# A change to a kernel

A Trainium2 kernel in Tile for eight cores. Each change is traced through the code before it is run; then its result is given, and at the end why.

## The inputs

From the reference program:

~~~python
kernel_name = 'mk_xattn_ffn_d2_seqx_r8_916309'
~~~

The reference program's inputs, by name, type and shape, before any split over the cores:

~~~text
x: bfloat16 [32, 64, 128]
ctx_1024: bfloat16 [32, 64, 128]
L0_xattn_Wq: bfloat16 [128, 128]
L0_xattn_bq: bfloat16 [128]
L0_xattn_Wk: bfloat16 [128, 128]
L0_xattn_bk: bfloat16 [128]
L0_xattn_Wv: bfloat16 [128, 128]
L0_xattn_bv: bfloat16 [128]
L0_xattn_Wo: bfloat16 [128, 128]
L0_xattn_bo: bfloat16 [128]
L0_ffn_w_gate: bfloat16 [128, 8]
L0_ffn_w_g: bfloat16 [8, 128, 176]
L0_ffn_w_u: bfloat16 [8, 128, 176]
L0_ffn_w_d: bfloat16 [8, 176, 128]
L1_xattn_Wq: bfloat16 [128, 128]
L1_xattn_bq: bfloat16 [128]
L1_xattn_Wk: bfloat16 [128, 128]
L1_xattn_bk: bfloat16 [128]
L1_xattn_Wv: bfloat16 [128, 128]
L1_xattn_bv: bfloat16 [128]
L1_xattn_Wo: bfloat16 [128, 128]
L1_xattn_bo: bfloat16 [128]
L1_ffn_gate_w: bfloat16 [128, 8]
L1_ffn_W1: bfloat16 [8, 128, 512]
L1_ffn_b1: bfloat16 [8, 512]
L1_ffn_W2: bfloat16 [8, 512, 128]
L1_ffn_b2: bfloat16 [8, 128]
~~~

## The kernel

This version passes the check below.

~~~python
import contextlib
import numpy as np
import concourse.bass as bass
from concourse import mybir
ACT = mybir.ActivationFunctionType
ALU = mybir.AluOpType
AX = mybir.AxisListType
BF = mybir.dt.bfloat16
F16 = mybir.dt.float16
F32 = mybir.dt.float32
U32 = mybir.dt.uint32
EPS = 1e-5
def input_shard_spec():
    eight = ("core_a", "core_b", "hbm")
    return {"x": (eight, None, None), "ctx_1024": (eight, None, None)}
def _consts():
    p = np.arange(128)
    ident = np.eye(128, dtype=np.float16)
    mv = np.zeros((128, 2, 32), np.float16)
    for i in range(2):
        for c in range(32):
            mv[:, i, c] = (c // 8) == 2 * i + p // 64
    m8 = np.zeros((128, 8), np.float16)
    for j in range(8):
        m8[:, j] = (p // 8) % 8 == j
    return np.ascontiguousarray(np.concatenate([ident, mv.reshape(128, 64), m8], axis=1))
def kernel(tc, ins, outs):
    nc = tc.nc
    c16_d = nc.inline_tensor(_consts(), name="c16")
    out = outs[0]
    NC0, NC1 = 11, 32
    RS8 = float(1.0 / np.sqrt(8.0))
    with contextlib.ExitStack() as es:
        cp = es.enter_context(tc.sbuf_pool(name="cp", bufs=1))
        wk = es.enter_context(tc.sbuf_pool(name="wk", bufs=2))
        hp_ = es.enter_context(tc.sbuf_pool(name="hp", bufs=4))
        pres = es.enter_context(tc.psum_pool(name="pres", bufs=1))
        pools = [es.enter_context(tc.psum_pool(name=f"pst{t}", bufs=3)) for t in range(2)]
        def big(t, shape, dt, name):
            return pools[t].tile(shape, dt, name=name, tag=f"big{t}")
        wz = cp.tile([128, 256], BF, name="wz")
        nc.vector.memset(wz[:], 0.0)
        def warm(t, n):
            wm = big(t, [128, 256], F32, "wm")
            for _ in range(n):
                nc.tensor.matmul(wm[:], lhsT=wz[:, 0:128], rhs=wz[:], start=True, stop=True)
        epst = cp.tile([128, 1], F32, name="epst")
        nc.vector.memset(epst[:], EPS)
        x_sb = cp.tile([128, 2, 128], BF, name="x_sb")
        ctx_sb = cp.tile([128, 2, 128], BF, name="ctx_sb")
        c16 = cp.tile([128, 200], F16, name="c16t")
        wn = [cp.tile([128, 4, 128], BF, name=f"wn{l}") for l in range(2)]
        vec = [cp.tile([128, 3], BF, name=f"vec{l}") for l in range(2)]
        rows = [cp.tile([1, 128], BF, name=f"bo{l}") for l in range(2)]
        wgate = [cp.tile([128, 8], BF, name=f"wgate{l}") for l in range(2)]
        gbc = cp.tile([128, 8], BF, name="gbc")
        wg = cp.tile([128, 8, 176], BF, name="wg")
        wu = cp.tile([128, 8, 176], BF, name="wu")
        wd = cp.tile([128, NC0, 128], BF, name="wd")
        w1 = cp.tile([128, 8, 512], BF, name="w1")
        w1b = cp.tile([128, 8, 512], BF, name="w1b")
        w1e = cp.tile([128, 8, 512], BF, name="w1e")
        w2 = cp.tile([128, NC1, 128], BF, name="w2")
        b2s = cp.tile([128, 128], BF, name="b2s")
        nc.gpsimd.memset(b2s[:], 0.0)
        ones_row = cp.tile([1, 128], BF, name="ones_row")
        nc.gpsimd.memset(ones_row[:], 1.0)
        mhalf = cp.tile([128, 1], F32, name="mhalf")
        nc.gpsimd.memset(mhalf[:], -0.5)
        tokview = lambda a: a.rearrange("b s d -> (b s) d").rearrange("(t p) d -> p t d", p=128)
        ld = nc.sync.dma_start
        def ld_w(l, i, n):
            ld(out=wn[l][:, i, :], in_=ins[f"L{l}_xattn_{n}"][:, :])
        def ld_v(l, i, n):
            with nc.allow_non_contiguous_dma(reason="bias column"):
                ld(out=vec[l][:, i:i + 1], in_=ins[f"L{l}_xattn_{n}"].rearrange("(p o) -> p o", o=1))
        ld(out=c16[:], in_=c16_d[:, :])
        ld(out=x_sb[:], in_=tokview(ins["x"]))
        ld(out=ctx_sb[:], in_=tokview(ins["ctx_1024"]))
        ld_w(0, 0, "Wk")
        ld_w(0, 1, "Wq")
        ld_v(0, 0, "bk")
        ld_v(0, 1, "bq")
        ld_w(0, 2, "Wv")
        ld_w(0, 3, "Wo")
        ld_v(0, 2, "bv")
        ld(out=rows[0][:], in_=ins["L0_xattn_bo"].rearrange("(o d) -> o d", o=1))
        ld(out=wg[:], in_=ins["L0_ffn_w_g"].rearrange("e d m -> d e m"))
        ld(out=wgate[0][:], in_=ins["L0_ffn_w_gate"][:, :])
        ld(out=wu[:], in_=ins["L0_ffn_w_u"].rearrange("e d m -> d e m"))
        for i, n in enumerate(("Wk", "Wq", "Wv", "Wo")):
            ld_w(1, i, n)
        ld(out=wd[:], in_=ins["L0_ffn_w_d"].rearrange("e m d -> (e m) d").rearrange("(p c) d -> p c d", p=128))
        for i, n in enumerate(("bk", "bq", "bv")):
            ld_v(1, i, n)
        ld(out=rows[1][:], in_=ins["L1_xattn_bo"].rearrange("(o d) -> o d", o=1))
        W1 = ins["L1_ffn_W1"]
        for q in range(2):
            ld(out=w1[:, 4 * q:4 * q + 4, :], in_=W1[4 * q:4 * q + 4].rearrange("e d f -> d e f"))
            ld(out=w1b[:, 4 * q:4 * q + 4, :],
               in_=W1[4 * q:4 * q + 4, 127:128, :].rearrange("e o f -> o e f").to_broadcast([128, 4, 512]))
        ld(out=w1e[127:128, :, :], in_=ins["L1_ffn_b1"].rearrange("(o e) f -> o e f", o=1))
        ld(out=wgate[1][:], in_=ins["L1_ffn_gate_w"][:, :])
        ld(out=gbc[:], in_=ins["L1_ffn_gate_w"][127:128, :].to_broadcast([128, 8]))
        ld(out=b2s[0:128:16, :], in_=ins["L1_ffn_b2"][:, :])
        ld(out=w2[:], in_=ins["L1_ffn_W2"].rearrange("e m d -> (e m) d").rearrange("(p c) d -> p c d", p=128))
        ident = c16[:, 0:128]
        mv = c16[:, 128:192].rearrange("p (i c) -> p i c", i=2)
        m8 = cp.tile([128, 8, 64], F16, name="m8")
        nc.gpsimd.tensor_copy(out=m8[:], in_=c16[:, 192:200].unsqueeze(2).to_broadcast([128, 8, 64]))
        id32 = cp.tile([128, 128], F32, name="id32")
        nc.gpsimd.tensor_copy(out=id32[:], in_=ident)
        v4 = [cp.tile([128, 16, 2, 32], F16, name=f"v4_{l}") for l in range(2)]
        nc.gpsimd.memset(v4[0][:], 0.0)
        kb = [cp.tile([128, 4, 64], F16, name=f"kb{l}") for l in range(2)]
        k8 = [cp.tile([128, 4, 8, 64], F16, name=f"k8_{l}") for l in range(2)]
        wT = [cp.tile([128, 4, 128], BF, name=f"wT{l}") for l in range(2)]
        vecf = [cp.tile([128, 2], F32, name=f"vecf{l}") for l in range(2)]
        nc.vector.tensor_copy(out=vecf[0][:], in_=vec[0][:, 0:2])
        nc.gpsimd.tensor_copy(out=vecf[1][:], in_=vec[1][:, 0:2])
        xres = [pres.tile([128, 512], F32, name=f"xres{t}") for t in range(2)]
        def res(t):
            return xres[t][:, 0:128]
        def acc(t, lhsT, rhs, start=False):
            return nc.tensor.matmul(res(t), lhsT=lhsT, rhs=rhs, start=start, stop=True, skip_group_check=True)
        def layernorm(src, xn, ncol, mode):
            st = wk.tile([128, 6], F32, name="st")
            ag = wk.tile([128, 2], F32, name="ag")
            rstd = wk.tile([128, 1], F32, name="rstd")
            nc.vector.bn_stats(out=st[:], in_=src)
            yield
            nc.vector.bn_aggr(out=ag[:], in_=st[:])
            ve = wk.tile([128, 1], F32, name="ve")
            if mode == "A":
                nc.scalar.activation(out=ve[:], in_=ag[:, 1:2], func=ACT.Ln, bias=epst[:])
                nc.scalar.activation(out=rstd[:], in_=ve[:], func=ACT.Exp, scale=-0.5)
                yield
            else:
                yield
                nc.vector.tensor_scalar_add(out=ve[:], in0=ag[:, 1:2], scalar1=EPS)
                nc.gpsimd.tensor_tensor(out=rstd[:], in0=ve[:], in1=mhalf[:], op=ALU.pow)
                yield
            nc.vector.tensor_scalar(out=xn[:, 0:ncol], in0=src[:, 0:ncol], scalar1=ag[:, 0:1], scalar2=rstd[:],
                                    op0=ALU.subtract, op1=ALU.mult)
        def w_prep(l, t, a, eng):
            pw = big(t, [128, 2, 128], F32, "pw")
            for i in range(2):
                nc.tensor.matmul(pw[:, i, :], lhsT=wn[l][:, 2 * a + i, :], rhs=ident, start=True, stop=True)
            eng(out=wT[l][:, 2 * a:2 * a + 2, :], in_=pw[:])
        def k_prep(l, t):
            pk = big(t, [128, 256], F32, "pk")
            nc.tensor.matmul(pk[:], lhsT=wT[l][:, 0, :], rhs=ctxT[:], start=True, stop=True)
            nc.scalar.activation(out=kb[l][:], in_=pk[:].rearrange("p (b k) -> p b k", b=4), func=ACT.Identity,
                                 bias=vecf[l][:, 0:1])
        def k_mask(l, t):
            nc.vector.tensor_tensor(out=k8[l][:, 2 * t:2 * t + 2, :, :],
                                    in0=kb[l][:, 2 * t:2 * t + 2, :].unsqueeze(2).to_broadcast([128, 2, 8, 64]),
                                    in1=m8[:].unsqueeze(1).to_broadcast([128, 2, 8, 64]), op=ALU.mult)
        def v_prep(l, t, engs):
            pv = big(t, [128, 4, 128], F32, "pv")
            for b in range(4):
                for u in range(2):
                    nc.tensor.matmul(pv[64 * u:64 * u + 64, b, :], lhsT=ctxT[:, 64 * b:64 * b + 64], rhs=wT[l][:, 2, :],
                                     start=True, stop=True)
            for i in range(2):
                for u in range(2):
                    c = 8 * (2 * i + u)
                    eng = nc.scalar.copy if engs[2 * i + u] == "A" else nc.vector.tensor_copy
                    eng(out=v4[l][64 * u:64 * u + 64, :, i, c:c + 8],
                        in_=pv[64 * u:64 * u + 64].rearrange("p b (g c) -> p (b g) c", g=4)[:, :, c:c + 8])
        def attention(l, t, src, mode):
            xn = wk.tile([128, 128], F16, name="xn")
            yield from layernorm(src, xn, 128, mode)
            pt = big(t, [128, 128], F16, "pt")
            nc.tensor.transpose(pt[:], xn[:], ident)
            yield
            xnT = wk.tile([128, 128], F16, name="xnTa")
            nc.vector.tensor_copy(out=xnT[:], in_=pt[:])
            pq = big(t, [128, 128], F32, "pq")
            nc.tensor.matmul(pq[:], lhsT=wT[l][:, 1, :], rhs=xnT[:], start=True, stop=True)
            yield
            qT = wk.tile([128, 128], F16, name="qT")
            nc.vector.tensor_scalar_add(out=qT[:], in0=pq[:], scalar1=vecf[l][:, 1:2])
            yield
            nm = wk.tile([128, 2, 8], F16, name="nm")
            p = wk.tile([128, 8, 128], F16, name="p")
            Ss = []
            for G in range(2):
                S = big(t, [128, 8, 64], F32, "S")
                Ss.append(S)
                for b2 in range(2):
                    nc.tensor.matmul(S[64 * b2:64 * b2 + 64, :, :],
                                     lhsT=qT[64 * G:64 * G + 64, 64 * b2:64 * b2 + 64],
                                     rhs=k8[l][64 * G:64 * G + 64, 2 * t + b2, :, :], start=True, stop=True)
            def scores_t(G):
                ST = big(t, [128, 4, 128], F32, "ST")
                first = True
                for i in range(4):
                    for b2 in range(2):
                        nc.tensor.matmul(ST[:, i, 64 * b2:64 * b2 + 64],
                                         lhsT=k8[l][64 * G:64 * G + 64, 2 * t + b2, 2 * i:2 * i + 2, :],
                                         rhs=qT[64 * G:64 * G + 64, 64 * b2:64 * b2 + 64], start=first, stop=False,
                                         skip_group_check=True)
                        first = False
                return ST
            def sub_max(G, ST):
                for i in range(4):
                    for u in range(2):
                        c = 2 * i + u
                        nc.tensor.matmul(ST[64 * u:64 * u + 64, i, :], lhsT=nm[:, G, c:c + 1].to_broadcast([128, 64]),
                                         rhs=ident, start=False, stop=True, skip_group_check=True)
                nc.scalar.activation(out=p[:, 4 * G:4 * G + 4, :], in_=ST[:], func=ACT.Exp, scale=RS8)
            def pv(G, od):
                for g in (2 * G, 2 * G + 1):
                    for i in range(2):
                        h = 2 * g + i
                        nc.tensor.matmul(od[32 * g:32 * g + 32, 1, :], lhsT=mv[:, i, :], rhs=p[:, h, :], start=(i == 0),
                                         stop=(i == 1), skip_group_check=True)
                    for b2 in range(2):
                        for i in range(2):
                            h = 2 * g + i
                            nc.tensor.matmul(od[32 * g:32 * g + 32, 0, 64 * b2:64 * b2 + 64],
                                             lhsT=v4[l][:, 4 * (2 * t + b2) + g, i, :],
                                             rhs=p[:, h, 64 * b2:64 * b2 + 64], start=False, stop=(i == 1),
                                             skip_group_check=True)
            ST0 = scores_t(0)
            yield
            nc.vector.tensor_reduce(out=nm[:, 0, :], in_=Ss[0][:], axis=AX.X, op=ALU.max, negate=True)
            sub_max(0, ST0)
            ST1 = scores_t(1)
            yield
            nc.vector.tensor_reduce(out=nm[:, 1, :], in_=Ss[1][:], axis=AX.X, op=ALU.max, negate=True)
            sub_max(1, ST1)
            yield
            od = big(t, [128, 2, 128], F32, "od")
            pv(0, od)
            yield
            pv(1, od)
            lnd = wk.tile([128, 128], F32, name="lnd")
            rd = wk.tile([128, 128], F32, name="rd")
            nc.scalar.activation(out=lnd[:], in_=od[:, 1, :], func=ACT.Ln)
            nc.scalar.activation(out=rd[:], in_=lnd[:], func=ACT.Exp, scale=-1.0)
            yield
            oT = wk.tile([128, 128], F16, name="oT")
            nc.vector.tensor_tensor(out=oT[:], in0=od[:, 0, :], in1=rd[:], op=ALU.mult)
            acc(t, ones_row[:], rows[l][:])
            acc(t, vec[l][:, 2:3].to_broadcast([128, 128]), wT[l][:, 3, :])
            acc(t, oT[:], wT[l][:, 3, :])
            yield
        def top2(lg):
            mx = wk.tile([128, 8], F32, name="mx")
            nc.vector.max(out=mx[:], in_=lg[:])
            return mx
        def bias_mask(lg, mx):
            nb = wk.tile([128, 1], F32, name="nb")
            nc.vector.tensor_scalar(out=nb[:], in0=mx[:, 0:1], scalar1=mx[:, 1:2], scalar2=-0.5, op0=ALU.add, op1=ALU.mult)
            th = wk.tile([128, 8], F32, name="th")
            nc.scalar.activation(out=th[:], in_=lg[:], func=ACT.Tanh, bias=nb[:])
            hm = wk.tile([128, 8], F32, name="hm")
            nc.vector.tensor_scalar(out=hm[:], in0=lg[:], scalar1=mx[:, 1:2], scalar2=0.5, op0=ALU.is_ge, op1=ALU.mult)
            return th, hm
        def gates(t, th, hm):
            gr = wk.tile([128, 8, 16], F16, name="gr")
            nc.vector.scalar_tensor_tensor(out=gr[:], in0=th[:].unsqueeze(2).to_broadcast([128, 8, 16]), scalar=1.0,
                                           in1=hm[:].unsqueeze(2).to_broadcast([128, 8, 16]), op0=ALU.add, op1=ALU.mult)
            pg = big(t, [128, 128], F32, "pg")
            nc.tensor.matmul(pg[:], lhsT=gr[:], rhs=ident, start=True, stop=True)
            return pg
        def gate_copy(pg):
            G = wk.tile([128, 128], BF, name="G")
            nc.vector.tensor_copy(out=G[:], in_=pg[:])
            return G
        def bc(G, n):
            return G[:].unsqueeze(1).to_broadcast([128, n, 128])
        def ffn0(t, mode):
            xn = wk.tile([128, 128], F32, name="xn32")
            yield from layernorm(res(t), xn, 128, mode)
            pt = big(t, [128, 128], F32, "pt32")
            nc.tensor.transpose(pt[:], xn[:], id32[:])
            yield
            xnT = wk.tile([128, 128], F16, name="xnT")
            xnT32 = wk.tile([128, 128], F32, name="xnT32")
            nc.vector.tensor_copy(out=xnT[:], in_=pt[:])
            nc.scalar.copy(out=xnT32[:], in_=pt[:])
            wgv = wg[:].rearrange("p e m -> p (e m)").rearrange("p (q c) -> p c q", c=NC0)
            wuv = wu[:].rearrange("p e m -> p (e m)").rearrange("p (q c) -> p c q", c=NC0)
            GRP = ((0, 4), (4, 4), (8, 3))
            def up(wv, j, name):
                c0, n = GRP[j]
                ps = big(t, [128, 4, 128], F32, name)
                for c in range(n):
                    nc.tensor.matmul(ps[:, c, :], lhsT=wv[:, c0 + c, :], rhs=xnT[:], start=True, stop=True)
                return ps
            def silu(j, pg_):
                n = GRP[j][1]
                sl = hp_.tile([128, 4, 128], BF, name="s")
                nc.scalar.activation(out=sl[:, 0:n, :], in_=pg_[:, 0:n, :], func=ACT.Silu)
                return sl
            def mul_u(j, sl, pu_):
                n = GRP[j][1]
                su = hp_.tile([128, 4, 128], BF, name="su")
                nc.vector.tensor_mul(out=su[:, 0:n, :], in0=sl[:, 0:n, :], in1=pu_[:, 0:n, :])
                return su
            def down(j, su, G):
                c0, n = GRP[j]
                h = hp_.tile([128, 4, 128], BF, name="h")
                nc.vector.tensor_mul(out=h[:, 0:n, :], in0=su[:, 0:n, :], in1=bc(G, n))
                for c in range(n):
                    acc(t, h[:, c, :], wd[:, c0 + c, :])
            pg0 = up(wgv, 0, "pg_")
            yield
            lg = big(t, [128, 8], F32, "lg")
            nc.tensor.matmul(lg[:], lhsT=xnT32[:], rhs=wgf[0][:], start=True, stop=True)
            s0 = silu(0, pg0)
            pu0 = up(wuv, 0, "pu_")
            mx = top2(lg)
            yield
            th, hm = bias_mask(lg, mx)
            pg1 = up(wgv, 1, "pg_")
            s1 = silu(1, pg1)
            yield
            pgt = gates(t, th, hm)
            su0 = mul_u(0, s0, pu0)
            yield
            G = gate_copy(pgt)
            pu1 = up(wuv, 1, "pu_")
            pg2 = up(wgv, 2, "pg_")
            s2 = silu(2, pg2)
            yield
            down(0, su0, G)
            su1 = mul_u(1, s1, pu1)
            pu2 = up(wuv, 2, "pu_")
            yield
            down(1, su1, G)
            su2 = mul_u(2, s2, pu2)
            yield
            down(2, su2, G)
            yield
        def ffn1(t, mode):
            xn = wk.tile([128, 128], F16, name="xn1")
            nc.gpsimd.memset(xn[:, 127:128], 1.0)
            yield from layernorm(res(t), xn, 127, mode)
            pt = big(t, [128, 128], F16, "pt1")
            nc.tensor.transpose(pt[:], xn[:], ident)
            yield
            xnT = wk.tile([128, 128], F16, name="xnT1")
            nc.vector.tensor_copy(out=xnT[:], in_=pt[:])
            w1v = w1e[:].rearrange("p e m -> p (e m)").rearrange("p (q c) -> p c q", c=NC1)
            def up(j):
                pz = big(t, [128, 4, 128], F32, "pz")
                for c in range(4):
                    nc.tensor.matmul(pz[:, c, :], lhsT=w1v[:, 4 * j + c, :], rhs=xnT[:], start=True, stop=True)
                a = hp_.tile([128, 4, 128], BF, name="a")
                nc.scalar.activation(out=a[:], in_=pz[:], func=ACT.Gelu)
                return a
            def down(j, a, G):
                h = hp_.tile([128, 4, 128], BF, name="h1")
                nc.vector.tensor_mul(out=h[:], in0=a[:], in1=bc(G, 4))
                for c in range(4):
                    acc(t, h[:, c, :], w2[:, 4 * j + c, :])
            lg = big(t, [128, 8], F32, "lg")
            nc.tensor.matmul(lg[:], lhsT=xnT[:], rhs=wgf[1][:], start=True, stop=True)
            a = [up(0)]
            mx = top2(lg)
            yield
            th, hm = bias_mask(lg, mx)
            a.append(up(1))
            yield
            pgt = gates(t, th, hm)
            a.append(up(2))
            yield
            G = gate_copy(pgt)
            acc(t, G[:], b2s[:])
            for j in range(8):
                down(j, a[j], G)
                if j + 3 < 8:
                    a.append(up(j + 3))
                if j == 7:
                    nc.vector.tensor_copy(out=ys[t][:], in_=res(t))
                yield
        def run(g, n=1):
            for _ in range(n):
                next(g)
        ys = [cp.tile([128, 128], BF, name=f"y{t}") for t in range(2)]
        wgf = [cp.tile([128, 8], F32, name="wgf0"), cp.tile([128, 8], F16, name="wgf1")]
        ctxT = cp.tile([128, 256], BF, name="ctxT")
        def stream(t, b_):
            yield from attention(0, t, x_sb[:, t, :], "A")
            yield from ffn0(t, "A")
            yield from attention(1, t, res(t), "A")
            yield from ffn1(t, "A")
        ET = mybir.EngineType
        with tc.manual_schedule(engines={ET.Activation}):
            nc.scalar.preload_act_table_set("natural_log_exp_and_others")
            A, B = stream(0, 0), stream(1, 0)
            for t in range(2):
                acc(t, ident, x_sb[:, t, :], start=True)
            run(A)
            run(B)
            run(A)
            run(B)
            pc = big(0, [128, 2, 128], F32, "pc")
            for t in range(2):
                nc.tensor.matmul(pc[:, t, :], lhsT=ctx_sb[:, t, :], rhs=ident, start=True, stop=True)
            nc.scalar.copy(out=ctxT[:], in_=pc[:].rearrange("p t d -> p (t d)"))
            w_prep(0, 0, 0, nc.scalar.copy)
            k_prep(0, 0)
            run(A)
            run(A)
            run(A)
            k_mask(0, 0)
            run(B)
            run(A)
            run(B)
            w_prep(0, 1, 1, nc.scalar.copy)
            v_prep(0, 1, "AAAA")
            run(A)
            run(B)
            k_mask(0, 1)
            nc.gpsimd.tensor_copy(out=wgf[0][:], in_=wgate[0][:])
            nc.gpsimd.memset(v4[1][:], 0.0)
            SEQ = 'ABABABABAwBAkBABApBsABABABABABA0BeA1BABABABABABABABABABABABABABABBgAABABABABABABABABABABBB'
            for c in SEQ:
                if c == "A":
                    run(A)
                elif c == "B":
                    run(B)
                elif c == "s":
                    nc.scalar.preload_act_table_set("silu_and_others")
                elif c == "e":
                    nc.scalar.preload_act_table_set("natural_log_exp_and_others")
                elif c == "g":
                    nc.scalar.preload_act_table_set("gelu_and_others")
                elif c == "w":
                    w_prep(1, 0, 0, nc.scalar.copy)
                    w_prep(1, 0, 1, nc.scalar.copy)
                elif c == "k":
                    k_prep(1, 0)
                    v_prep(1, 0, "AAAA")
                elif c == "0":
                    k_mask(1, 0)
                elif c == "1":
                    k_mask(1, 1)
                elif c == "p":
                    nc.gpsimd.tensor_sub(out=wgf[1][:], in0=wgate[1][:], in1=gbc[:])
                    for q in range(8):
                        nc.gpsimd.tensor_sub(out=w1e[0:127, q:q + 1, :], in0=w1[0:127, q:q + 1, :],
                                             in1=w1b[0:127, q:q + 1, :])
        ov = out.rearrange("b s d -> (b s) d").rearrange("(r t p) d -> t p r d", r=8, p=128)
        evs = [cp.tile([128, 8, 128], BF, name=f"every{t}") for t in range(2)]
        for t in range(2):
            with tc.collective(replica_groups=[list(range(8))], shared_outs=[evs[t][:]], sems=1) as cc:
                (recv,) = cc.sems
                cc.remote_dma_broadcast_einops(evs[t][:], ys[t][:], remote_sem=recv, repeat="R p f -> S p R f")
                cc.wait_inc(recv, 16, acquire=[evs[t][:]])
            nc.sync.dma_start(out=ov[t], in_=evs[t][:])
~~~

## The check

Each version is built for the chip and then run in the instruction-level simulator with its race detector on. The run must end, and the outputs must be finite and agree with the reference within bounds. A version can fail by a data race, a semaphore race, a deadlock, NaN or inf, wrong values, a read of memory that it has not written, or a refusal by the build. The simulator fills memory that was never written with NaN and refuses most reads of bytes that still belong to an earlier tile. Tile gives a tile its slot at its first write; tiles of one tag take their slots in the order in which the code first writes them, while other ready work may be reordered; a deadlock over slots is found when the kernel is built.

## Change 1, to the kernel above

~~~diff
--- before.py
+++ after.py
@@ -40,10 +40,11 @@
             return pools[t].tile(shape, dt, name=name, tag=f"big{t}")
         wz = cp.tile([128, 256], BF, name="wz")
         nc.vector.memset(wz[:], 0.0)
-        def warm(t, n):
-            wm = big(t, [128, 256], F32, "wm")
-            for _ in range(n):
-                nc.tensor.matmul(wm[:], lhsT=wz[:, 0:128], rhs=wz[:], start=True, stop=True)
+        wm = pres.tile([128, 512], F32, name="wm")
+        def warm(after, n):
+            with tc.high_priority(offset=-100000), (tc.issue_after(after.ins) if after is not None else contextlib.nullcontext()):
+                for _ in range(n):
+                    nc.tensor.matmul(wm[:, 0:256], lhsT=wz[:, 0:128], rhs=wz[:], start=True, stop=True)
         epst = cp.tile([128, 1], F32, name="epst")
         nc.vector.memset(epst[:], EPS)
         x_sb = cp.tile([128, 2, 128], BF, name="x_sb")
@@ -118,7 +119,7 @@
         vecf = [cp.tile([128, 2], F32, name=f"vecf{l}") for l in range(2)]
         nc.vector.tensor_copy(out=vecf[0][:], in_=vec[0][:, 0:2])
         nc.gpsimd.tensor_copy(out=vecf[1][:], in_=vec[1][:, 0:2])
-        xres = [pres.tile([128, 512], F32, name=f"xres{t}") for t in range(2)]
+        xres = [pres.tile([128, 256], F32, name=f"xres{t}") for t in range(2)]
         def res(t):
             return xres[t][:, 0:128]
         def acc(t, lhsT, rhs, start=False):
@@ -172,12 +173,12 @@
             xn = wk.tile([128, 128], F16, name="xn")
             yield from layernorm(src, xn, 128, mode)
             pt = big(t, [128, 128], F16, "pt")
-            nc.tensor.transpose(pt[:], xn[:], ident)
+            warm(nc.tensor.transpose(pt[:], xn[:], ident), 2)
             yield
             xnT = wk.tile([128, 128], F16, name="xnTa")
             nc.vector.tensor_copy(out=xnT[:], in_=pt[:])
             pq = big(t, [128, 128], F32, "pq")
-            nc.tensor.matmul(pq[:], lhsT=wT[l][:, 1, :], rhs=xnT[:], start=True, stop=True)
+            warm(nc.tensor.matmul(pq[:], lhsT=wT[l][:, 1, :], rhs=xnT[:], start=True, stop=True), 4)
             yield
             qT = wk.tile([128, 128], F16, name="qT")
             nc.vector.tensor_scalar_add(out=qT[:], in0=pq[:], scalar1=vecf[l][:, 1:2])
@@ -207,8 +208,9 @@
                 for i in range(4):
                     for u in range(2):
                         c = 2 * i + u
-                        nc.tensor.matmul(ST[64 * u:64 * u + 64, i, :], lhsT=nm[:, G, c:c + 1].to_broadcast([128, 64]),
+                        im = nc.tensor.matmul(ST[64 * u:64 * u + 64, i, :], lhsT=nm[:, G, c:c + 1].to_broadcast([128, 64]),
                                          rhs=ident, start=False, stop=True, skip_group_check=True)
+                warm(im, 4)
                 nc.scalar.activation(out=p[:, 4 * G:4 * G + 4, :], in_=ST[:], func=ACT.Exp, scale=RS8)
             def pv(G, od):
                 for g in (2 * G, 2 * G + 1):
@@ -219,10 +221,11 @@
                     for b2 in range(2):
                         for i in range(2):
                             h = 2 * g + i
-                            nc.tensor.matmul(od[32 * g:32 * g + 32, 0, 64 * b2:64 * b2 + 64],
+                            io = nc.tensor.matmul(od[32 * g:32 * g + 32, 0, 64 * b2:64 * b2 + 64],
                                              lhsT=v4[l][:, 4 * (2 * t + b2) + g, i, :],
                                              rhs=p[:, h, 64 * b2:64 * b2 + 64], start=False, stop=(i == 1),
                                              skip_group_check=True)
+                return io
             ST0 = scores_t(0)
             yield
             nc.vector.tensor_reduce(out=nm[:, 0, :], in_=Ss[0][:], axis=AX.X, op=ALU.max, negate=True)
@@ -235,7 +238,7 @@
             od = big(t, [128, 2, 128], F32, "od")
             pv(0, od)
             yield
-            pv(1, od)
+            warm(pv(1, od), 8)
             lnd = wk.tile([128, 128], F32, name="lnd")
             rd = wk.tile([128, 128], F32, name="rd")
             nc.scalar.activation(out=lnd[:], in_=od[:, 1, :], func=ACT.Ln)
@@ -245,7 +248,7 @@
             nc.vector.tensor_tensor(out=oT[:], in0=od[:, 0, :], in1=rd[:], op=ALU.mult)
             acc(t, ones_row[:], rows[l][:])
             acc(t, vec[l][:, 2:3].to_broadcast([128, 128]), wT[l][:, 3, :])
-            acc(t, oT[:], wT[l][:, 3, :])
+            warm(acc(t, oT[:], wT[l][:, 3, :]), 12)
             yield
         def top2(lg):
             mx = wk.tile([128, 8], F32, name="mx")
@@ -276,7 +279,7 @@
             xn = wk.tile([128, 128], F32, name="xn32")
             yield from layernorm(res(t), xn, 128, mode)
             pt = big(t, [128, 128], F32, "pt32")
-            nc.tensor.transpose(pt[:], xn[:], id32[:])
+            warm(nc.tensor.transpose(pt[:], xn[:], id32[:]), 4)
             yield
             xnT = wk.tile([128, 128], F16, name="xnT")
             xnT32 = wk.tile([128, 128], F32, name="xnT32")
@@ -306,7 +309,8 @@
                 h = hp_.tile([128, 4, 128], BF, name="h")
                 nc.vector.tensor_mul(out=h[:, 0:n, :], in0=su[:, 0:n, :], in1=bc(G, n))
                 for c in range(n):
-                    acc(t, h[:, c, :], wd[:, c0 + c, :])
+                    i_d = acc(t, h[:, c, :], wd[:, c0 + c, :])
+                return i_d
             pg0 = up(wgv, 0, "pg_")
             yield
             lg = big(t, [128, 8], F32, "lg")
@@ -334,14 +338,14 @@
             down(1, su1, G)
             su2 = mul_u(2, s2, pu2)
             yield
-            down(2, su2, G)
+            warm(down(2, su2, G), 12)
             yield
         def ffn1(t, mode):
             xn = wk.tile([128, 128], F16, name="xn1")
             nc.gpsimd.memset(xn[:, 127:128], 1.0)
             yield from layernorm(res(t), xn, 127, mode)
             pt = big(t, [128, 128], F16, "pt1")
-            nc.tensor.transpose(pt[:], xn[:], ident)
+            warm(nc.tensor.transpose(pt[:], xn[:], ident), 4)
             yield
             xnT = wk.tile([128, 128], F16, name="xnT1")
             nc.vector.tensor_copy(out=xnT[:], in_=pt[:])
@@ -393,8 +397,10 @@
         with tc.manual_schedule(engines={ET.Activation}):
             nc.scalar.preload_act_table_set("natural_log_exp_and_others")
             A, B = stream(0, 0), stream(1, 0)
-            for t in range(2):
-                acc(t, ident, x_sb[:, t, :], start=True)
+            warm(None, 22)
+            i_x = acc(0, ident, x_sb[:, 0, :], start=True)
+            with tc.issue_after(i_x.ins):
+                acc(1, ident, x_sb[:, 1, :])
             run(A)
             run(B)
             run(A)
~~~

### Trace

1. The hunks, in order.
 - `warm`: the tile from tag `big{t}` is replaced by one permanent `wm = pres.tile([128, 512], F32, name="wm")`. Its matmuls go to `wm[:, 0:256]`, at lowered priority, behind `after.ins`.
 - `xres`: each tile shrinks from `[128, 512]` to `[128, 256]` F32, in pool `pres`, bufs=1, with names (tags) `xres0` and `xres1`.
 - `attention`: `warm` is called after the transpose (2), the q matmul (4), the `sub_max` matmuls (4), `pv(1, od)` (8, with `pv` now returning `io`) and the last `acc` (12).
 - `ffn0`: `warm` after the transpose (4) and after `down(2, ...)` (12, with `down` returning `i_d`).
 - `ffn1`: `warm` after the transpose (4).
 - Prologue: `warm(None, 22)`. `acc(0, ..., start=True)` stays, and `acc(1, ...)` now runs with `start=False` under `tc.issue_after(i_x.ins)`.

2. Operands of the new matmuls. `lhsT=wz[:, 0:128]` and `rhs=wz[:]` are BF16 in SBUF, 128x128 and 128x256. The output is 256 fp32 columns, 1024 bytes, inside one bank. `nc.vector.memset(wz[:], 0.0)` writes all of `wz` before any call, and it is traced earlier, so the dependency is a plain read after write. The results are 0 and no line reads `wm`. Values cannot be harmed through this tile.

3. Can `start=True` on `wm` clear bits of a live accumulation? The Trainium skill's PSUM page says that `first_mm` clears the bits of the whole 2 KiB bank on the quadrants written. `wm` is 512 x 4 = 2048 bytes, a full bank, so no other tile can sit in it if it starts on a bank boundary. The open groups in `xres` and `ST` are therefore outside its zero region. This closes on the shape `[128, 512]`.

4. Names returned. `acc` returns the matmul. In `sub_max`, `im` is bound in the inner loop, whose last trip is i=3, u=1. In `pv`, `io` is bound at g=2G+1, b2=1, i=1, and `return io` stands after the loops. In `ffn0.down`, `i_d` is bound for n=4, 4 and 3, last at c=2 for j=2. No name is unbound when `warm` uses `after.ins`. `contextlib` is imported, so `nullcontext()` resolves.

5. Could the new edges close a cycle? Each `warm` matmul gets an edge from an earlier TensorE instruction to a later one on the same engine. `wm` is a single tile, written first by `warm(None, 22)` and never replaced, so it waits for no slot. Nothing waits for a `warm` matmul except later writers of `wm`, also on TensorE. `acc(1)` waits on `acc(0)`, which depends only on `ident` and `x_sb`. No cycle appears.

6. The residual's first write. Before the change both residuals began with `start=True`. Now `acc(1, ident, x_sb[:, 1, :])` has `start=False`, and every later `acc` has `start=False` too. For residual 1 to be seeded by overwrite, its bits must have been cleared, and the only candidate is `acc(0, ..., start=True)`. That requires `xres[0]` and `xres[1]` to lie in one bank: 1024 + 1024 = 2048 bytes. All writes cover partitions 0-127, so all four quadrants are cleared. In that layout columns 0-127 and 256-383 are disjoint and the order from `issue_after` makes the overwrite right. Everything therefore rests on where the two tiles land.

7. The bank budget. Before the change, `pres` held two 2048-byte tiles, 4096 bytes. `pools[0]` and `pools[1]` have bufs=3 and one tag each. The largest tile, `S` with 8 x 64 x 4 = 2048 bytes, gives 3 x 2048 = 6144 bytes per pool, 12288 for both. The total was 16384 bytes, exactly the 16 KiB of a partition, so no bank was free.
 After it, in plain bytes: `wm` 2048 + `xres0` 1024 + `xres1` 1024 = 4096, plus 12288, again 16384. This fits only if two 1024-byte tiles can be packed into one bank.

8. Can they be packed? Tile pads a PSUM tile to one bank, and two live tiles never share a bank. The names `xres0` and `xres1` are different tags, so they get separate slots, and both live until the final copies to `ys`. With padding, `pres` takes 3 x 2048 = 6144 bytes, and the total is 6144 + 12288 = 18432 bytes against 16384. That is nine banks of eight. No line of the diff reduces `bufs=3` of the `pst` pools, so nothing gives a bank back.

9. A counter-reading: the old `[128, 512]` shape, of which only 128 columns were used, may have been written to fill a bank by hand, which would suggest that smaller tiles do pack. The `start=False` on `acc(1)` shows the same intention. The code alone cannot settle it, but the padding rule is stated for PSUM without exception, so the packed reading is the weaker one.

10. If packing did occur, what else would be at risk? Stream A's `bn_stats` on `res(0)` (VectorE read) could overlap stream B's `acc(1, ...)` (TensorE write) in one bank and the same quadrants. The Trainium skill's PSUM page says that such a pair collides even on disjoint columns. Tile serializes same-bank pairs within a tensor, and these would be two tensors. Whether its tracker covers two tiles packed in one bank is not shown, so this remains a possible bank conflict rather than a certain one.

11. That needs a ninth bank, so it cannot come before the failure in step 8.

12. Weighing. The `warm` operands, names and ordering hold. The fault met first is space: three permanent tiles in `pres`, each padded to a bank, plus six rotating banks exceed the eight available, and this is found at the build on every schedule. Behind it stands a possible PSUM conflict if the two residuals share a bank. The forecast is a refusal for lack of PSUM space, with the remaining doubt on whether half-bank tiles may be packed.

Verdict before the run: the build refuses it (chance of passing: 34 in 100).

### Result

The version was refused by the build.

~~~text
ValueError: Not enough space for pool "pst1" with 6 kb per partition, max_allocated=0 in MemoryType.PSUM. There was 2 banks left
Pool allocated at kernel.py:47
~~~

## Trying a fix

Step 8 found this fault. `pres` takes 3 banks and `pst0` another 3; `pst1` needs 6 kb, 3 banks, and the message reports 2 left. `xres0` and `xres1` must become halves of one 2048-byte tile, which keeps `wm` and supplies the shared bank that `acc(1, ...)` without `start` needs.

~~~diff
--- before.py
+++ after.py
@@ -120,7 +120,7 @@
         nc.vector.tensor_copy(out=vecf[0][:], in_=vec[0][:, 0:2])
         nc.gpsimd.tensor_copy(out=vecf[1][:], in_=vec[1][:, 0:2])
-        xres = [pres.tile([128, 256], F32, name=f"xres{t}") for t in range(2)]
+        xres = pres.tile([128, 2, 256], F32, name="xres")
         def res(t):
-            return xres[t][:, 0:128]
+            return xres[:, t, 0:128]
         def acc(t, lhsT, rhs, start=False):
             return nc.tensor.matmul(res(t), lhsT=lhsT, rhs=rhs, start=start, stop=True, skip_group_check=True)
~~~

`pres` now needs 2 banks and the two `pst` pools 6, exactly 8. `acc(0, ...)` clears the common bank and the edge from `issue_after` puts `acc(1, ...)` behind it, so its first write overwrites. The new risk is engines meeting in that bank; being one tile, its accesses from two engines are serialized. Those added dependencies follow program order and should close no cycle. A pass is likely, with some doubt left for faults that the refusal hid. Chance of passing: 86 in 100.

The patched version passed the check.

The run confirms that the pools fit and that both residuals work as halves of one tile, on which the seeding of residual 1 without `start` relies. The patch cures the fault and keeps `wm`, every `warm` call and the shared bank. It gives up independent access by two engines to the two residuals, since accesses in one bank of one tile are serialized. The patched version was not run on a chip.

## Why change 1 failed

The deciding rule comes from the description of Tile's pools: each PSUM tile is padded to one bank, and tiles of different names, where no `tag=` is given, are different tags with slots of their own. Before the change `pres` held just the two residuals, two banks beside the six of the `pst` pools, so the kernel fitted with no bank spare.

On a chip. The build refuses this version, so no program exists and nothing reaches a chip.

The trace in hindsight. The forecast was right, and steps 7 and 8 decided it. Step 5 says too much in one clause: the 22 matmuls of `warm(None, 22)` get no edge from `issue_after`, because `after` is None and `nullcontext()` is entered; its conclusion that no cycle appears does not depend on it. The doubt of step 9, whether half-bank tiles may be packed, is settled by the refusal. Step 10 left open whether the tracker covers two packed tiles, and no such layout was built. The patched version does share the bank, but as slices of one tile, where Tile serializes same-bank accesses of two engines. Step 11's case, `start=False` in a bank that nothing cleared, is absent from the patched version, since `acc(0, ...)` clears the bank that holds both halves of `xres`; that case itself was not run.

To carry over. Count PSUM in whole banks: for each tag, the largest tile rounded up to whole banks, times `bufs`. Shrinking a separate tile below 2 KiB frees nothing, while slices of one tile that fits in a bank share that bank.
